# A change to a kernel

A Trainium2 kernel in Tile. Each change is traced through the code before it is run; then its result is given, and at the end why.

## The kernel

This version passes the check below. Parts that the changes do not touch are left out, as marked.

~~~python
# ... lines 1 to 3 stand in the diff
import concourse.tile as tile
from concourse import mybir
from concourse.bass import ts
from concourse.masks import make_identity
from concourse._compat import with_exitstack
F32 = mybir.dt.float32
BF16 = mybir.dt.bfloat16
I32 = mybir.dt.int32
U8 = mybir.dt.uint8
I8 = mybir.dt.int8
AF = mybir.ActivationFunctionType
OP = mybir.AluOpType
AX = mybir.AxisListType
PSUM = bass.MemoryType.PSUM
DRAM = bass.MemoryType.DRAM
P = 128
N = 4096
F = 512
NT = N // P
NB = 512
NBLK = N // NB
NJ = NB // P
FC = F // P
G = 2
MG = 8
HID = 1024
HC = HID // P
HF = F // 2
# ... lines 32 to 34 left out
HS = 8
DM = 64
HN = P // 2
GC = 6
GB = 7
KW = 512
FAR = -1e30
WIDE = 21
# ... lines 43 to 55 left out
class Part:
    def __init__(self, t, lo, hi, last):
        self.t, self.lo, self.hi, self.last = t, lo, hi, last
        top = t * P
        r = 3 if t == 0 else 1
        self.segs = []
        j = lo
        while j < hi:
            lim = min(hi, (j // 1024 + 1) * 1024)
# ... lines 65 to 83 left out
        room = lambda lam: math.ceil((lam + 4.2 * math.sqrt(lam)) / P)
        self.n = room(sum(lams))
        self.chunks = [min(room(lam), self.n) for lam in lams]
        self.blocks = max(self.chunks)
# ... lines 88 to 91 left out
        steps = math.ceil(self.n / GC)
        size = min(max(1, round(self.n / steps / 2)), GC // 2)
        for _ in range(steps - 1):
# ... lines 95 to 105 left out
    cuts = [0, 256, 1024, 2304, N]
# ... lines 107 to 109 left out
    def __init__(self, name, heads, dim, dest_first):
        self.name, self.heads, self.dim, self.dest_first = name, heads, dim, dest_first
        self.aug = heads > 1
        self.width = dim + 1 if self.aug else dim
# ... lines 114 to 131 left out
):
    nc = tc.nc
    st0 = Stage("l0", 8, 64, dest_first=False)
    st1 = Stage("l1", 8, 64, dest_first=True)
    st2 = Stage("l2", 1, 512, dest_first=True)
    const = ctx.enter_context(tc.tile_pool(name="const", bufs=1))
    dram = ctx.enter_context(tc.tile_pool(name="dram", bufs=1, space=DRAM))
# ... lines 139 to 147 left out
    for st in (st0, st1, st2):
        hs = st.heads
        st.h_d = dram.tile([N, hs * st.width], F32, name=f"h_{st.name}")
        st.d_row = dram.tile([hs * NT, P], F32, name=f"drow_{st.name}")
        st.u_row = dram.tile([hs * NT, P], F32, name=f"urow_{st.name}")
        st.v_row = dram.tile([hs * NT, P], F32, name=f"vrow_{st.name}")
        st.s = const.tile([P, hs, NT], F32, name=f"s_{st.name}")
        st.d = const.tile([P, hs, NT], F32, name=f"d_{st.name}")
        st.d2 = const.tile([P, hs, NT], F32, name=f"d2_{st.name}")
# ... lines 157 to 159 left out
    def load_projection(pool, st, w, a):
        hs, dm = st.heads, st.dim
        w_sb = pool.tile([P, FC, hs, dm], F32, name=f"w_{st.name}")
        for c in range(FC):
            nc.sync.dma_start(w_sb[:, c], w[:, ts(c, P), :].rearrange("k f o -> f k o"))
        wa = pool.tile([P, FC, 2, hs], F32, name=f"wa_{st.name}")
        with tc.tile_pool(name=f"wload_{st.name}", bufs=2) as wp:
            for side in range(2):
                ab = wp.tile([P, hs, dm], F32, name="ab")
                nc.sync.dma_start(ab, a[:, ts(side, dm)].partition_broadcast(P))
                at = side if st.dest_first else 1 - side
                for c in range(FC):
                    prod = wp.tile([P, hs, dm], F32, name="prod")
                    nc.vector.tensor_mul(prod, w_sb[:, c], ab)
                    nc.vector.tensor_reduce(wa[:, c, at, :], prod, AX.X, OP.add)
        return w_sb, wa
    def project(sb, ps, st, proj, src, t):
        w_sb, wa = proj
        hs, dm = st.heads, st.dim
        xt = sb.tile([P, FC, P], F32, name="xt")
        pt = ps.tile([P, FC, P], F32, name="pt")
# ... lines 181 to 183 left out
        ph = ps.tile([P, hs, dm], F32, name="ph")
# ... lines 185 to 199 left out
        for lo in range(0, total, P):
# ... lines 201 to 206 left out
    def row_shifts(st, first):
        hs = st.heads
        with tc.tile_pool(name=f"mx_{st.name}", bufs=1) as big, tc.tile_pool(
            name=f"mx2_{st.name}", bufs=2
        ) as sb, tc.tile_pool(name=f"mxp_{st.name}", bufs=2, space=PSUM) as ps:
# ... lines 212 to 226 left out
                    raw = sb.tile([P, N], I32, name="raw")
# ... lines 228 to 261 left out
        cs = pool.tile([P, w], F32, name="cs")
        step = w if w <= 512 else w // 2
        for lo in range(0, w, step):
# ... lines 265 to 272 left out
        tiles = []
# ... lines 274 to 331 left out
        hs, dm, w = st.heads, st.dim, st.width
# ... lines 333 to 381 left out
            xr = sb.tile([P, F], F32, name="xr")
            nc.sync.dma_start(xr, x[ts(b * NJ + j, P), :])
            nc.gpsimd.tensor_add(o[:, j, :], o[:, j, :], xr)
        tiles = [o[:, j, :] for j in range(NJ)]
# ... lines 386 to 391 left out
    with tc.tile_pool(name="pre1", bufs=1) as big, tc.tile_pool(name="pre", bufs=3) as sb, \
            tc.tile_pool(name="prep", bufs=2, space=PSUM) as ps:
        proj = load_projection(big, st0, w0, a0)
        for t in range(NT):
            xr = sb.tile([P, F], F32, name="xr")
            nc.sync.dma_start(xr, x[ts(t, P), :])
            project(sb, ps, st0, proj, xr, t)
    row_shifts(st0, first=True)
    heads_attention(st0, True, st1, (w1, a1), finish0)
    row_shifts(st1, first=False)
    heads_attention(st1, False, st2, (wo, ao), finish1)
    st = st2
    row_shifts(st, first=False)
    with tc.tile_pool(name="big_l2", bufs=1) as big, tc.tile_pool(name="sb_l2", bufs=2) as sb, \
            tc.tile_pool(name="wk_l2", bufs=2) as wk, \
            tc.tile_pool(name="acc_l2", bufs=1, space=PSUM) as pacc, \
            tc.tile_pool(name="ps_l2", bufs=1, space=PSUM) as ps:
# ... lines 409 to 428 left out
        cs = big.tile([P, FC], F32, name="cs")
        nc.vector.tensor_copy(cs, pcs)
        for b in range(NBLK):
# ... lines 432 to 471 left out
                xr = sb.tile([P, F], F32, name="xr")
# ... lines 473 to 480 left out
            tiles = [y[:, j, :] for j in range(NJ)]
# ... lines 482 to 502 left out
):
    nc = tc.nc
    pts = parts()
    for n, p in enumerate(pts):
        p.first = sum(q.n for q in pts[:n])
        p.at = sum(q.blocks for q in pts[:n])
    total = sum(p.n for p in pts)
    blocks_ = sum(p.blocks for p in pts)
    most = max(p.blocks for p in pts)
    longest = max(p.n for p in pts)
    kmax = max(p.k for p in pts)
    widest = max(sum(p.n for p in pts if p.t == t) for t in range(NT))
    const = ctx.enter_context(tc.tile_pool(name="sconst", bufs=1))
    dram = ctx.enter_context(tc.tile_pool(name="sdram", bufs=1, space=DRAM))
# ... lines 517 to 519 left out
    ident_b = const.tile([P, P], BF16, name="s_identb")
# ... lines 521 to 524 left out
    nc.gpsimd.memset(share, 1.0 / N)
    eps = const.tile([P, 1], F32, name="s_eps")
    nc.gpsimd.memset(eps, EPS)
    iota_n = const.tile([P, P], F32, name="iota_n")
    nc.gpsimd.iota(iota_n, [[1, P]], base=0, channel_multiplier=0, allow_small_or_imprecise_dtypes=True)
    half = const.tile([P, 2], F32, name="half")
    nc.gpsimd.memset(half, 0.0)
    for h in range(2):
        nc.gpsimd.memset(half[h * HN : (h + 1) * HN, h : h + 1], 0.5)
    idx = const.tile([P, total], I32, name="idx")
    nl = const.tile([P, total], F32, name="nl")
    hole = const.tile([P, total, 3], BF16, name="hole")
    nc.gpsimd.memset(hole, 0.0)
    s1 = const.tile([P, blocks_ * P], BF16, name="s1")
    class Stage2:
        def __init__(self, name, heads, dim, dest_first):
            self.name, self.heads, self.dim, self.dest_first = name, heads, dim, dest_first
            self.row = F + heads if heads > 1 else F + 2
            self.part = HF + heads // 2
            self.wide = HF + heads
            self.table = dram.tile([N + 1, self.row], F32, name=f"table_{name}")
            self.s = const.tile([P, NT, heads], F32, name=f"ss_{name}")
            self.s3 = const.tile([P, NT, 2, 3, heads], BF16, name=f"s3_{name}")
            self.xparts = const.tile([P, FC, NT], F32, name=f"xparts_{name}")
    st0 = Stage2("t0", 8, 64, dest_first=False)
# ... lines 550 to 556 stand in the diff
            for j in range(2):
                mine = st.w[:, c, j, :HF]
                if hs > 1:
                    nc.sync.dma_start(
                        mine.rearrange("p (k o) -> p k o", o=dm),
                        w[ts(j, hs // 2), ts(c, P), :].rearrange("k f o -> f k o"),
# ... lines 563 to 586 stand in the diff
            nc.tensor.transpose(pt[:, c, :], src[:, ts(c, P)], ident)
        xt = sb.tile([P, FC, P], F32, name="xt")
        for c in range(FC):
            nc.scalar.activation(
# ... lines 591 to 604 stand in the diff
        if hs == 1:
            nc.scalar.copy(hrow[:, 0:1], ones[:n])
        for j, ph in enumerate(halves):
            part = HF + hs // 2 if hs > 1 else HF + j
            at = j * st.part if hs > 1 else 1 + j * HF
            nc.scalar.copy(hrow[:, at : at + part], ph[:n, :part])
        nc.sync.dma_start(st.table[t * P : t * P + n, :], hrow)
        st.hrow = hrow
        if t < NT:
            for j, ph in enumerate(halves):
                m = hs // 2 if hs > 1 else 1 - j
                if m:
                    nc.scalar.copy(st.s[:, t, j * m : (j + 1) * m], ph[:, st.wide - m :])
    def split_s(sb, st, lo, n):
        shape = [P, n, 2, st.heads]
        s2 = sb.tile([P, 8, 2, HS], F32, name="s2")[:, :n, :, : st.heads]
        nc.vector.tensor_tensor(
            s2,
            st.s[:, lo : lo + n, None, :].to_broadcast(shape),
            half[:, None, :, None].to_broadcast(shape),
            op=OP.mult,
        )
        part = st.s3[:, lo : lo + n]
        nc.vector.tensor_copy(part[:, :, :, 0, :], s2)
        nc.vector.tensor_sub(s2, s2, part[:, :, :, 0, :])
        nc.vector.tensor_copy(part[:, :, :, 1, :], s2)
        nc.vector.tensor_sub(part[:, :, :, 2, :], s2, part[:, :, :, 1, :])
    def project_mean(sb, ps, st):
        mean = sb.tile([P, FC], F32, name="mean")
        nc.vector.tensor_reduce(mean, st.xparts, AX.X, OP.add)
        nc.vector.tensor_scalar_mul(mean, mean, 1.0 / N)
        project_out(sb, st, project_in(ps, st, lambda c: mean[:, c : c + 1], 1), NT, 1)
    def mean_of_all_but(pool, ps, st, t):
        rest = pool.tile([P, 2, FC], F32, name="rest_mean")
        for i, (lo, hi) in enumerate(((0, t), (t + 1, NT))):
# ... lines 640 to 645 left out
        halves = project_in(ps, st, lambda c: rest[:, 0, c : c + 1], 1)
# ... lines 647 to 649 left out
        for j, ph in enumerate(halves):
            part = HF + st.heads // 2 if st.heads > 1 else HF + j
# ... lines 652 to 655 left out
        lo = 0 if st.heads > 1 else 1
        mid = st.row // 2
        for a, b in ((lo, mid), (mid, st.row)):
            pm = ps.tile([P, st.wide], F32, name="ph")
# ... lines 660 to 662 left out
    def edge_constants(big):
        frac = big.tile([P, KW], BF16, name="frac")
# ... lines 665 to 668 left out
        places = big.tile([P, N // KW, P], BF16, name="places")
# ... lines 670 to 674 left out
        iota_e = big.tile([P, most * P], F32, name="iota_e")
        nc.gpsimd.iota(iota_e, [[1, most * P]], base=0, channel_multiplier=0, allow_small_or_imprecise_dtypes=True)
        iota_k = big.tile([P, longest, kmax], F32, name="iota_k")
        nc.gpsimd.iota(iota_k, [[-P, longest], [1, kmax]], base=0, channel_multiplier=0, allow_small_or_imprecise_dtypes=True)
        row1 = big.tile([P, 2], F32, name="row1")
        nc.gpsimd.iota(row1, [[0, 2]], base=1, channel_multiplier=1, allow_small_or_imprecise_dtypes=True)
# ... lines 681 to 684 left out
        own_b = big.tile([P, kmax + 2], BF16, name="own_b")
        nc.gpsimd.memset(own_b, 0.0)
        nc.gpsimd.tensor_copy(own_b[:, kmax:], own)
        before = big.tile([P, P], F32, name="before")
        nc.gpsimd.memset(before, 1.0)
        nc.gpsimd.affine_select(
            before, before, pattern=[[1, P]], compare_op=OP.is_gt, fill=0.0, base=0, channel_multiplier=-1
        )
        nc.gpsimd.memset(before[:HN, HN:], 0.0)
        after = big.tile([P, P], F32, name="after")
        nc.gpsimd.memset(after, -1.0)
        nc.gpsimd.affine_select(
            after, after, pattern=[[-1, P]], compare_op=OP.is_ge, fill=0.0, base=0, channel_multiplier=1
        )
        nc.gpsimd.tensor_copy(before[HN:, HN:], after[HN:, HN:])
        values = []
        for i, value in enumerate((-8192.0, 2.0**-14 - 1.0)):
            tile_ = big.tile([P, 1], F32, name=f"value{i}")
            nc.gpsimd.memset(tile_, value)
            values.append(tile_)
        def by_parts(name, of, rows=slice(0, P), rest=None):
            out_ = big.tile([P, len(pts)], F32, name=name)
            if rest is not None:
                nc.gpsimd.memset(out_, rest)
            v = 0
            while v < len(pts):
                e = v
                while e < len(pts) and of(pts[e]) == of(pts[v]):
                    e += 1
                nc.gpsimd.memset(out_[rows, v:e], float(of(pts[v])))
                v = e
            return out_
# ... lines 717 to 734 stand in the diff
        counts = big.tile([P, nv], F32, name="counts")
# ... lines 736 to 782 stand in the diff
            nc.scalar.activation(signs, lst, AF.Sign, bias=under, accum_out=balance)
            deg = degs[:, v : v + 1]
            nc.gpsimd.tensor_scalar(deg, balance, 0.5, k / 2, op0=OP.mult, op1=OP.add)
            sum_ = deg
            if p.lo > 0:
                nc.gpsimd.tensor_add(degsum, degsum, deg)
                sum_ = degsum
            elif not p.last:
                nc.gpsimd.tensor_copy(degsum, deg)
# ... lines 792 to 879 stand in the diff
        nc.vector.tensor_scalar(worst[:, 0:1], worst[:, 0:1], 1.0, None, op0=OP.is_ge)
# ... lines 881 to 888 stand in the diff
        nc.tensor.matmul(pf[:1], worst[:, 0:1], ones, start=True, stop=True)
        nc.vector.tensor_copy(flag, pf[:1])
    def blocks_in(p, lo, m):
        out = []
        for i in range(p.blocks):
            mine = [(g, c - lo) for g, c in enumerate((i, p.off + i)) if i < p.chunks[g] and lo <= c < lo + m]
            if len(mine) == 2:
                out.append((i, slice(0, 2), slice(mine[0][1], mine[1][1] + 1, p.off)))
            elif mine:
                g, c = mine[0]
                out.append((i, slice(g, g + 1), slice(c, c + 1)))
        return out
    class Unit:
        def __init__(self, t, runs, slots):
            self.t, self.runs, self.slots = t, runs, slots
            self.chunks = [c for first, n in runs for c in range(first, first + n)]
            self.n = len(self.chunks)
            self.first = self.last = False
        def cut(self, m):
            (first, n), = self.runs
            one = Unit(self.t, [(first, m)], [[k for k in slots if k < m] for slots in self.slots])
            two = Unit(self.t, [(first + m, n - m)], [[k - m for k in slots if k >= m] for slots in self.slots])
            one.first, two.last = self.first, self.last
            return [one, two]
        def pick(self, a, base=0):
            at = 0
            for first, n in self.runs:
                yield slice(at, at + n), a[:, first - base : first - base + n]
                at += n
# ... lines 918 to 930 left out
    class Attention:
        def __init__(self, st, gp, wk, pacc, ps):
            self.st, self.gp, self.wk, self.pacc, self.ps = st, gp, wk, pacc, ps
            self.s, self.ls, self.acc, self.den, self.seen = {}, {}, {}, {}, {}
# ... lines 935 to 945 left out
        def spread(self, t):
            st, hs = self.st, self.st.heads
            base, n = parts_of(t)[0].first, sum(p.n for p in parts_of(t))
            wide = n > WIDE
            for name, of in (("s", self.s), ("ls", self.ls)):
                of[t] = self.wk.tile(
# ... lines 952 to 1002 left out
                u.wp = self.ps.tile([P, GC, hs], F32, name="wp")
# ... lines 1004 to 1086 left out
        nc.scalar.activation(ex, o, AF.Relu, scale=-1.0)
        nc.scalar.activation(ex, ex, AF.Exp, scale=-1.0)
# ... lines 1089 to 1097 left out
        nc.scalar.activation(r, lg, AF.Exp, scale=-0.5)
# ... lines 1099 to 1104 left out
    def heads_layer(gp, wk, sb, pp, st, nxt, fetch, finish, clear):
        many = [t for i in range(8) for t in (1 + i, NT // 2 - 1 - i)][: NT // 2 - 1]
# ... lines 1107 to 1110 left out
        with tc.tile_pool(name=f"ha_{st.name}", bufs=2, space=PSUM, reuse_waits="tile") as pacc, \
                tc.tile_pool(name=f"hp_{st.name}", bufs=1, space=PSUM, reuse_waits="tile") as one, \
                tc.tile_pool(name=f"hq_{st.name}", bufs=2, space=PSUM, reuse_waits="tile") as ps, \
# ... lines 1114 to 1130 left out
            def norm(t, o, rest):
                rest()
                xt = turn_in(pp, ps, nxt, o, t)
# ... lines 1134 to 1150 left out
            ways, out_ = [], set()
            for i, u in enumerate(units):
                pos = order.index(u.t)
                spread = None
                if u.first and pos + 2 < NT:
# ... lines 1156 to 1158 left out
                if i + 1 < len(units):
                    at.weights(units[i + 1])
                if i == len(units) - 3:
                    mrow = mean_of_all_but(pp, ps, nxt, u.t)
                at.add(u)
                if i + GB < len(units):
                    at.gather(units[i + GB])
                run(split)
                run(rows)
                run(norm)
                if u.first and pos > 0:
                    ways.append((divide, order[pos - 1]))
                    run(divide)
                if spread:
                    spread()
            ways.append((divide, order[-1]))
            while ways:
                for of in (project, rows, split, norm, divide):
                    run(of)
                    if of is rows and len(out_) == NT:
                        finish_mean(ps, nxt, mrow)
    layers = ctx.enter_context(ExitStack())
    late = layers.enter_context(tc.tile_pool(name="late", bufs=1, side="right"))
# ... lines 1182 to 1208 stand in the diff
    pp = layers.enter_context(tc.tile_pool(name="lp", bufs=2, side="right", reuse_waits="tile"))
    more = layers.enter_context(tc.tile_pool(name="lg", bufs=GB - GT, side="right", reuse_waits="tile"))
    turns = [0]
    def gp():
        turns[0] += 1
        return (keep if (turns[0] - 1) % GB < GT else more).tile([P, GC, F + HS], F32, name="g")
    def fetch0(t):
        xr = sb.tile([P, F], F32, name="xr", bufs=3)
        nc.sync.dma_start(xr, x[ts(t, P), :])
        return xr
    def finish0(o, t, xr):
        nc.vector.tensor_add(o, o, xr)
        norm = layernorm(sb, o)
        def rest():
            norm()
            nc.sync.dma_start(x1_d[ts(t, P), :], o)
        return rest
    heads_layer(gp, wk, sb, pp, st0, st1, fetch0, finish0, True)
    heads_layer(gp, wk, sb, pp, st1, st2, lambda t: None, lambda o, t, _: elu(sb, o), False)
    layers.close()
    with tc.tile_pool(name="tb", bufs=1, side="right", reuse_waits="tile") as big, \
            tc.tile_pool(name="ta", bufs=2, space=PSUM, reuse_waits="tile") as pacc, \
            tc.tile_pool(name="tp", bufs=1, space=PSUM, reuse_waits="tile") as ps, tc.manual_schedule():
        few = NT - 12
        blocks = [[NT - 1, NT - 2], [NT - 3 - i for i in range(NJ)]]
        blocks += [[1 + b, few // 2 - b, few // 2 + 1 + b, few - b] for b in range(few // NJ)]
# ... lines 1235 to 1240 left out
        at = Attention(st2, lambda: keep.tile([P, GC, F + HS], F32, name="g"), wk, pacc, ps)
# ... lines 1242 to 1256 left out
        def turn(t, o):
# ... lines 1258 to 1263 left out
            pt = ps.tile([P, FC, P], F32, name="pt")
# ... lines 1265 to 1267 left out
            if j == nb - 1:
                per = HC // nb
# ... lines 1270 to 1291 left out
            xr = sb.tile([P, F], F32, name="xr", bufs=3)
# ... lines 1293 to 1309 left out
        for last, block in zip(blocks, blocks[1:]):
            chunks = sum(u.n for u in units if u.t in block)
            pace.update((t, 2 * len(last) / chunks) for t in block)
        due, folded = 0.0, None
        for i, u in enumerate(units):
            if i == 2:
                pb = ps.tile([P, HC], F32, name="pt")
# ... lines 1317 to 1359 left out
    full = nc.values_load(flag[0:1, 0:1], min_val=0, max_val=P, skip_runtime_bounds_check_because="a sum of 128 zeros and ones")
    with tc.If(full > 0):
        dense_path(tc, x, adj, adj_t, *rest)
def kernel(**inputs):
# ... lines 1364 to 1383 left out
    arrays, args = {}, []
    for name, a in host.items():
        a = np.ascontiguousarray(a)
        arrays[f"in_{name}_dram"] = a
        args.append(
            nc.dram_tensor(f"in_{name}_dram", a.shape, mybir.dt.from_np(a.dtype), kind="ExternalInput").ap()
# ... lines 1390 to 1395 left out
~~~

## The check

Each version is built for the chip and then run in the instruction-level simulator with its race detector on. The run must end, and the outputs must be finite and agree with the reference within bounds. A version can fail by a data race, a semaphore race, a deadlock, NaN or inf, wrong values, a read of memory that it has not written, or a refusal by the build. The simulator fills memory that was never written with NaN and refuses most reads of bytes that still belong to an earlier tile. Tile gives a tile its slot at its first write; tiles of one tag take their slots in the order in which the code first writes them, while other ready work may be reordered; a deadlock over slots is found when the kernel is built.

## Change 1, to the kernel above

~~~diff
--- before.py
+++ after.py
@@ -1,3 +1,5 @@
+import heapq
+import itertools
 import math
 from contextlib import ExitStack
 import concourse.bass as bass
@@ -550,7 +552,7 @@
     st1 = Stage2("t1", 8, 64, dest_first=True)
     st2 = Stage2("t2", 1, 512, dest_first=True)
     x1_d = dram.tile([N, F], F32, name="sx1_d")
-    def load_projection(pool, st, w, a):
+    def load_projection(pool, sb, st, w, a):
         hs, dm = st.heads, st.dim
         st.w = pool.tile([P, FC, 2, st.wide], F32, name=f"sw_{st.name}")
         for c in range(FC):
@@ -563,24 +565,27 @@
                     )
                 else:
                     nc.sync.dma_start(mine, w[0, ts(c, P), ts(j, HF)])
-        with tc.tile_pool(name=f"swload_{st.name}", bufs=2) as wp:
-            for side in range(2):
-                ab = wp.tile([P, hs, dm], F32, name="sab")
-                nc.sync.dma_start(ab, a[:, ts(side, dm)].partition_broadcast(P))
-                d = (side == 1) == st.dest_first
-                for c in range(FC):
-                    prod = wp.tile([P, 2, HF], F32, name="sprod")
-                    nc.gpsimd.tensor_mul(
-                        prod, st.w[:, c, :, :HF], ab.rearrange("p h d -> p (h d)").rearrange("p (j f) -> p j f", j=2)
-                    )
-                    if hs > 1:
-                        at = HF if d else HF + hs // 2
-                        nc.vector.tensor_reduce(
-                            st.w[:, c, :, at : at + hs // 2],
-                            prod.rearrange("p j (h d) -> p j h d", d=dm), AX.X, OP.add,
-                        )
-                    else:
-                        nc.vector.tensor_reduce(st.w[:, c, int(d), HF:], prod, AX.XY, OP.add)
+        def products(side, c, ab):
+            prod = sb.tile([P, 2, HF], F32, name="sprod")
+            nc.gpsimd.tensor_mul(
+                prod, st.w[:, c, :, :HF], ab.rearrange("p h d -> p (h d)").rearrange("p (j f) -> p j f", j=2)
+            )
+            return lambda: sums(side, c, prod)
+        def sums(side, c, prod):
+            d = (side == 1) == st.dest_first
+            if hs > 1:
+                at = HF if d else HF + hs // 2
+                nc.vector.tensor_reduce(
+                    st.w[:, c, :, at : at + hs // 2],
+                    prod.rearrange("p j (h d) -> p j h d", d=dm), AX.X, OP.add,
+                )
+            else:
+                nc.vector.tensor_reduce(st.w[:, c, int(d), HF:], prod, AX.XY, OP.add)
+        for side in range(2):
+            ab = sb.tile([P, 8 * 64], F32, name="sab", bufs=1).rearrange("p (h d) -> p h d", d=dm)
+            nc.sync.dma_start(ab, a[:, ts(side, dm)].partition_broadcast(P))
+            for c in range(FC):
+                yield lambda: products(side, c, ab)
     def turn_in(sb, ps, st, src, t):
         pt = ps.tile([P, FC, P], F32, name="pt", tag="ph")
         for c in range(FC):
@@ -591,14 +596,13 @@
                 xt[:, c, :], pt[:, c, :], AF.Copy, accum_out=st.xparts[:, c, t : t + 1]
             )
         return xt
+    def project_half(ps, st, columns, j, n=P):
+        ph = ps.tile([P, st.wide], F32, name="ph")
+        for c in range(FC):
+            nc.tensor.matmul(ph[:n], columns(c), st.w[:, c, j], start=(c == 0), stop=(c == FC - 1))
+        return ph
     def project_in(ps, st, columns, n=P):
-        halves = []
-        for j in range(2):
-            ph = ps.tile([P, st.wide], F32, name="ph")
-            for c in range(FC):
-                nc.tensor.matmul(ph[:n], columns(c), st.w[:, c, j], start=(c == 0), stop=(c == FC - 1))
-            halves.append(ph)
-        return halves
+        return [project_half(ps, st, columns, j, n) for j in range(2)]
     def project_out(sb, st, halves, t, n=P):
         hs = st.heads
         hrow = sb.tile([P, F + HS], F32, name="hrow")[:n, : st.row]
@@ -717,18 +721,42 @@
         others = slice(HN, P)
         mids = by_parts("mids", lambda p: 0.5 - p.chunks[1] * P, others, 0.5)
         ends_at = by_parts("ends_at", lambda p: -p.n * P, others, 0.0)
-        return frac, places, iota_e, iota_k, row1, own_b, before, values, mids, ends_at, by_parts
-    def signs_of(sb, t, pieces=1):
-        raw = sb.tile([P, N], I32, name="raw", bufs=2)
-        sg = sb.tile([P, N], BF16, name="sg")
-        w = N // pieces
-        for i in range(pieces):
-            nc.sync.dma_start(raw[:, ts(i, w)], adj[ts(t, P), ts(i, w)])
-        for i in range(pieces):
-            nc.scalar.activation(sg[:, ts(i, w)], raw[:, ts(i, w)], AF.Sign)
-        return sg
-    def find_edges(big, sb, ps, pk, constants, sg, beside):
-        frac, places, iota_e, iota_k, row1, own_b, before, (less, under), mids, ends_at, by_parts = constants
+        rooms = {
+            "k": by_parts("room_k", lambda p: p.k - 0.5),
+            "n": by_parts("room_n", lambda p: p.chunks[0] * P),
+            "all": by_parts("room", lambda p: p.n * P),
+        }
+        nc.gpsimd.memset(rooms["n"][HN:], 2.0 * N * longest)
+        return frac, places, iota_e, iota_k, row1, own_b, before, values, mids, ends_at, rooms
+    class Clock:
+        def __init__(self):
+            self.now, self.due, self.count, self.spare, self.idle = 0.0, [], 0, 0.0, []
+        def later(self, delay, fn, *args):
+            self.count += 1
+            heapq.heappush(self.due, (self.now + delay, self.count, fn, args))
+        def tick(self, cost):
+            end = self.now + cost
+            self.spare = min(self.spare + 0.92 * cost, 2.5)
+            while True:
+                if self.due and self.due[0][0] <= end:
+                    at, _, fn, args = heapq.heappop(self.due)
+                    self.now = max(self.now, at)
+                    fn(*args)
+                elif self.idle and self.spare > 0 and self.idle[0][0] <= end:
+                    at, cost_, fn, args = self.idle.pop(0)
+                    self.now = max(self.now, at)
+                    self.spare -= cost_
+                    fn(*args)
+                else:
+                    break
+            self.now = end
+        def drain(self):
+            while self.due or self.idle:
+                self.spare = 1.0
+                self.tick(1.0)
+    HW = N // 2
+    def find_edges(big, sb, ps, pk, constants, clock, between):
+        frac, places, iota_e, iota_k, row1, own_b, before, (less, under), mids, ends_at, rooms = constants
         nv = len(pts)
         over = big.tile([P, 4, nv], F32, name="over")
         degs = big.tile([P, nv], F32, name="degs")
@@ -736,47 +764,54 @@
         starts = big.tile([P, nv], F32, name="starts")
         ends = big.tile([P, nv], F32, name="ends")
         degsum = big.tile([P, 1], F32, name="degsum")
-        places_of = []
-        for v, p in enumerate(pts):
-            t, k, c0, nch = p.t, p.k, p.first, p.n
-            if t > 0:
-                sg = signs_of(sb, t)
-            size = sum(8 * r for _, _, r in p.segs)
-            cand = sb.tile([P, size], F32, name="cand", bufs=1 if t == 0 else 2, tag="cand0" if t == 0 else "cand")
-            at = 0
+        heavy = [v for v, p in enumerate(pts) if p.t < 8]
+        light = [v for v, p in reversed(list(enumerate(pts))) if p.t >= 8]
+        turns_ = [light.pop(0)]
+        while heavy or light:
+            turns_ += heavy[:1] + light[:2]
+            heavy, light = heavy[1:], light[2:]
+        assert sorted(turns_) == list(range(nv))
+        tiles = []
+        for v in turns_:
+            if pts[v].t not in tiles:
+                tiles.append(pts[v].t)
+        windows = []
+        for v in turns_:
+            p = pts[v]
             for w0_ in range(p.lo // 1024 * 1024, p.hi, 1024):
-                a, b = max(w0_, p.lo), min(w0_ + 1024, p.hi)
-                key = pk.tile([P, 1024], F32, name="key")
-                for j in [a] + list(range((a // KW + 1) * KW, b, KW)):
-                    e, w = min(b, (j // KW + 1) * KW), j // KW
-                    out_ = key[:, j - w0_ : e - w0_]
-                    nc.tensor.matmul(out_, ident_b, sg[:, j:e], start=True, stop=False)
-                    nc.tensor.matmul(out_, places[:, w], frac[:, j - w * KW : e - w * KW], start=False, stop=True)
-                for j, n, r in p.segs:
-                    if not a <= j < b:
-                        continue
-                    part = key[:, j - w0_ : j - w0_ + n]
-                    for i in range(r):
-                        nc.vector.max(out=cand[:, at : at + 8], in_=part)
-                        if i < r - 1:
-                            left = sb.tile([P, 256], F32, name="left")[:, :n]
-                            nc.vector.match_replace(
-                                out=left, in_to_replace=cand[:, at : at + 8], in_values=part, imm_value=-1.0
-                            )
-                            part = left
-                        at += 8
-            r8 = 8 * p.segs[0][2]
-            skip = sum(n <= r8 for _, n, _ in p.segs)
-            last = cand.rearrange("p (s e) -> p s e", e=r8)[:, skip:, r8 - 1]
-            nc.vector.tensor_reduce(over[:, 0, v : v + 1], last, AX.X, OP.max)
-            lst = sb.tile([P, kmax], F32, name="lst")[:, :k]
-            for i in range(k // 8):
-                nc.vector.max(out=lst[:, ts(i, 8)], in_=cand)
-                if i < k // 8 - 1:
-                    nc.vector.match_replace(
-                        out=cand, in_to_replace=lst[:, ts(i, 8)], in_values=cand, imm_value=-1.0
-                    )
-            qs = sb.tile([P, kmax + 1], F32, name="qs")[:, : k + 1]
+                windows.append((v, w0_, max(w0_, p.lo), min(w0_ + 1024, p.hi)))
+        raws, sgs, keys = {}, {}, {}
+        def load(t, h, pieces=1):
+            raw = sb.tile([P, HW], I32, name="raw", bufs=4)
+            w = HW // pieces
+            for i in range(pieces):
+                nc.sync.dma_start(raw[:, ts(i, w)], adj[ts(t, P), h * HW + i * w : h * HW + (i + 1) * w])
+            raws[t, h] = raw
+        def sign(t, h, pieces=1):
+            raw = raws.pop((t, h))
+            name, bufs = ("sg0", 2) if t == 0 else ("sg", 4)
+            sg = sgs[t, h] = sb.tile([P, HW], BF16, name=name, bufs=bufs)
+            w = HW // pieces
+            for i in range(pieces):
+                nc.scalar.activation(sg[:, ts(i, w)], raw[:, ts(i, w)], AF.Sign)
+            if stream:
+                load(*stream.pop(0))
+        def fill(i):
+            if i >= len(windows):
+                return
+            v, w0_, a, b = windows[i]
+            key = keys[i] = pk.tile([P, 1024], F32, name="key")
+            for j in [a] + list(range((a // KW + 1) * KW, b, KW)):
+                e, w = min(b, (j // KW + 1) * KW), j // KW
+                out_ = key[:, j - w0_ : e - w0_]
+                sg = sgs[pts[v].t, j // HW]
+                nc.tensor.matmul(out_, ident_b, sg[:, j % HW : j % HW + e - j], start=True, stop=False)
+                nc.tensor.matmul(out_, places[:, w], frac[:, j - w * KW : e - w * KW], start=False, stop=True)
+            clock.spare -= 0.86 * (b - a) / 1024
+        def front(v, lst):
+            p = pts[v]
+            k = p.k
+            qs = sb.tile([P, kmax + 1], F32, name="qs", bufs=3)[:, : k + 1]
             nc.scalar.activation(qs[:, :k], lst, AF.Identity, bias=less, scale=8192.0)
             signs = sb.tile([P, kmax], F32, name="signs")[:, :k]
             balance = sb.tile([P, 1], F32, name="balance")
@@ -792,88 +827,165 @@
             if p.last:
                 mean = sb.tile([P, 3], F32, name="mean_of")
                 nc.gpsimd.tensor_scalar(mean[:, 0:1], sum_, 0.5, None, op0=OP.is_lt)
+                nc.gpsimd.tensor_add(counts[:, v : v + 1], deg, mean[:, 0:1])
                 nc.gpsimd.tensor_scalar(mean[:, 1:2], sum_, 0.5, None, op0=OP.is_gt)
                 nc.gpsimd.tensor_scalar(mean[:, 2:3], sum_, 0.5, float(N), op0=OP.is_lt, op1=OP.mult)
                 nc.gpsimd.tensor_mul(qs[:, 0:1], qs[:, 0:1], mean[:, 1:2])
                 nc.gpsimd.tensor_add(qs[:, 0:1], qs[:, 0:1], mean[:, 2:3])
-                nc.gpsimd.tensor_add(counts[:, v : v + 1], deg, mean[:, 0:1])
             else:
                 nc.gpsimd.tensor_copy(counts[:, v : v + 1], deg)
-            deg = counts[:, v : v + 1]
-            def place(v=v, p=p, k=k, c0=c0, nch=nch, qs=qs, deg=deg):
-                prs = ps.tile([P, 1], F32, name="prs", tag="small")
-                nc.tensor.matmul(prs, before, deg, start=True, stop=True)
-                nc.scalar.activation(qs[:, k:], prs, AF.Identity, bias=ends_at[:, v : v + 1], scale=-1.0)
-                lim = sb.tile([P, 1], F32, name="lim")
-                nc.gpsimd.tensor_sub(lim, deg, mids[:, v : v + 1])
-                first = starts[:, v : v + 1]
-                nc.scalar.activation(first, prs, AF.Identity, bias=mids[:, v : v + 1], scale=-1.0)
-                nc.scalar.activation(ends[:, v : v + 1], prs, AF.Identity, bias=lim)
-                wide = p.blocks * P
-                here = s1[:, p.at * P : p.at * P + wide]
-                sides = sb.tile([P, 2, most * P], BF16, name="sides")[:, :, :wide]
-                nc.scalar.activation(sides[:, 0], iota_e[:, :wide], AF.Sign, bias=first)
-                nc.scalar.activation(sides[:, 1], iota_e[:, :wide], AF.Sign, bias=ends[:, v : v + 1], scale=-1.0)
-                nc.gpsimd.tensor_add(here, sides[:, 0], sides[:, 1])
-                rhs = sb.tile([P, 2 * (kmax + 2)], BF16, name="rhs")[:, : 2 * (k + 2)].rearrange("p (h w) -> p h w", h=2)
-                rest = sb.tile([P, 2 * (kmax + 1)], BF16, name="rest")[:, : 2 * (k + 1)].rearrange("p (h w) -> p h w", h=2)
-                q2 = sb.tile([P, 2 * (kmax + 1)], F32, name="q2")[:, : 2 * (k + 1)].rearrange("p (h w) -> p h w", h=2)
-                shape = [P, 2, k + 1]
-                for h in range(2):
-                    nc.scalar.activation(rhs[:, h, : k + 1], qs, AF.Copy, scale=half[:, h : h + 1])
-                nc.gpsimd.tensor_mul(q2, qs[:, None, :].to_broadcast(shape), half[:, :, None].to_broadcast(shape))
-                nc.gpsimd.tensor_sub(rest, q2, rhs[:, :, : k + 1])
-                nc.gpsimd.tensor_copy(rhs[:, :, k + 1], row1)
-                per = 512 // (k + 2)
-                for lo in range(0, nch, per):
-                    m = min(per, nch - lo)
-                    pl = ps.tile([P, m, k + 2], F32, name="pl")
-                    nc.tensor.matmul(
-                        pl, ident_b, own_b[:, None, kmax - k :].to_broadcast([P, m, k + 2]), start=True, stop=False
+            lim = sb.tile([P, 1], F32, name="lim")
+            nc.gpsimd.tensor_sub(lim, counts[:, v : v + 1], mids[:, v : v + 1])
+            clock.later(2.2, middle, v, qs, lim)
+        def middle(v, qs, lim):
+            p = pts[v]
+            k = p.k
+            prs = ps.tile([P, 1], F32, name="prs", tag="small")
+            nc.tensor.matmul(prs, before, counts[:, v : v + 1], start=True, stop=True)
+            clock.spare -= 0.5
+            nc.scalar.activation(qs[:, k:], prs, AF.Identity, bias=ends_at[:, v : v + 1], scale=-1.0)
+            first = starts[:, v : v + 1]
+            nc.scalar.activation(first, prs, AF.Identity, bias=mids[:, v : v + 1], scale=-1.0)
+            nc.scalar.activation(ends[:, v : v + 1], prs, AF.Identity, bias=lim)
+            wide = p.blocks * P
+            here = s1[:, p.at * P : p.at * P + wide]
+            sides = sb.tile([P, 2, most * P], BF16, name="sides", bufs=1)[:, :, :wide]
+            nc.scalar.activation(sides[:, 0], iota_e[:, :wide], AF.Sign, bias=first)
+            nc.scalar.activation(sides[:, 1], iota_e[:, :wide], AF.Sign, bias=ends[:, v : v + 1], scale=-1.0)
+            rhs = sb.tile([P, 2 * (kmax + 2)], BF16, name="rhs", bufs=3)[:, : 2 * (k + 2)].rearrange("p (h w) -> p h w", h=2)
+            rest = sb.tile([P, 2 * (kmax + 1)], BF16, name="rest", bufs=3)[:, : 2 * (k + 1)].rearrange("p (h w) -> p h w", h=2)
+            q2 = sb.tile([P, 2 * (kmax + 1)], F32, name="q2")[:, : 2 * (k + 1)].rearrange("p (h w) -> p h w", h=2)
+            shape = [P, 2, k + 1]
+            for h in range(2):
+                nc.scalar.activation(rhs[:, h, : k + 1], qs, AF.Copy, scale=half[:, h : h + 1])
+            nc.gpsimd.tensor_mul(q2, qs[:, None, :].to_broadcast(shape), half[:, :, None].to_broadcast(shape))
+            nc.gpsimd.tensor_copy(rhs[:, :, k + 1], row1)
+            nc.gpsimd.tensor_add(here, sides[:, 0], sides[:, 1])
+            nc.gpsimd.tensor_sub(rest, q2, rhs[:, :, : k + 1])
+            per = 512 // (k + 2)
+            clock.later(1.8 + 4.5e-3 * wide, back, v, rhs, rest, list(range(0, p.n, per)), per)
+        def back(v, rhs, rest, los, per):
+            p = pts[v]
+            k, c0, nch, lo = p.k, p.first, p.n, los[0]
+            m = min(per, nch - lo)
+            pl = ps.tile([P, m, k + 2], F32, name="pl")
+            nc.tensor.matmul(
+                pl, ident_b, own_b[:, None, kmax - k :].to_broadcast([P, m, k + 2]), start=True, stop=False
+            )
+            last = None
+            for block, groups, chunks in blocks_in(p, lo, m):
+                for of, w in ((rhs, k + 2), (rest, k + 1)):
+                    if last:
+                        nc.tensor.matmul(*last, start=False, stop=False)
+                    clock.spare -= 0.14
+                    last = pl[:, chunks, :w], s1[:, ts(p.at + block, P)], of[:, groups, :w]
+            nc.tensor.matmul(*last, start=False, stop=True)
+            cs = slice(c0 + lo, c0 + lo + m)
+            nc.scalar.copy(nl[:, cs], pl[:, :, k + 1])
+            nc.gpsimd.tensor_scalar(hole[:, cs, 0], nl[:, cs], -0.5, FAR, op0=OP.is_lt, op1=OP.mult)
+            kk = None
+            if k >= 100:
+                kk = sb.tile([P, longest], F32, name="kk")[:, :m]
+                nc.scalar.copy(kk, pl[:, :, k])
+            clock.later(1.6, pick, v, rhs, rest, los, per, pl, kk)
+        def pick(v, rhs, rest, los, per, pl, kk):
+            p = pts[v]
+            k, c0, nch, lo = p.k, p.first, p.n, los[0]
+            m = min(per, nch - lo)
+            cs = slice(c0 + lo, c0 + lo + m)
+            src = sb.tile([P, longest], F32, name="src")[:, :m]
+            sel = sb.tile([P, 512], F32, name="sel", bufs=1)[:, : m * k].rearrange("p (m k) -> p m k", k=k)
+            if kk is None:
+                shape = [P, m, k]
+                nc.vector.tensor_tensor(
+                    sel, iota_k[:, lo : lo + m, :k], pl[:, :, k : k + 1].to_broadcast(shape), op=OP.is_equal
+                )
+                nc.vector.tensor_tensor(sel, sel, pl[:, :, :k], op=OP.mult)
+                nc.vector.tensor_reduce(src, sel, AX.X, OP.add)
+                cost = 0.2 + 2.6e-3 * m * k
+            else:
+                for c in range(m):
+                    nc.vector.scalar_tensor_tensor(
+                        sel[:, c], iota_k[:, lo + c, :k], kk[:, c : c + 1], pl[:, c, :k],
+                        op0=OP.is_equal, op1=OP.mult, accum_out=src[:, c : c + 1],
                     )
-                    last = None
-                    for block, groups, chunks in blocks_in(p, lo, m):
-                        for of, w in ((rhs, k + 2), (rest, k + 1)):
-                            if last:
-                                nc.tensor.matmul(*last, start=False, stop=False)
-                            last = pl[:, chunks, :w], s1[:, ts(p.at + block, P)], of[:, groups, :w]
-                    nc.tensor.matmul(*last, start=False, stop=True)
-                    cs = slice(c0 + lo, c0 + lo + m)
-                    nc.scalar.copy(nl[:, cs], pl[:, :, k + 1])
-                    nc.gpsimd.tensor_scalar(hole[:, cs, 0], nl[:, cs], -0.5, FAR, op0=OP.is_lt, op1=OP.mult)
-                    src = sb.tile([P, longest], F32, name="src")[:, :m]
-                    sel = sb.tile([P, 512], F32, name="sel")[:, : m * k].rearrange("p (m k) -> p m k", k=k)
-                    if k < 100:
-                        shape = [P, m, k]
-                        nc.vector.tensor_tensor(
-                            sel, iota_k[:, lo : lo + m, :k], pl[:, :, k : k + 1].to_broadcast(shape), op=OP.is_equal
-                        )
-                        nc.vector.tensor_tensor(sel, sel, pl[:, :, :k], op=OP.mult)
-                        nc.vector.tensor_reduce(src, sel, AX.X, OP.add)
-                    else:
-                        kk = sb.tile([P, longest], F32, name="kk")[:, :m]
-                        nc.scalar.copy(kk, pl[:, :, k])
-                        for c in range(m):
-                            nc.vector.scalar_tensor_tensor(
-                                sel[:, c], iota_k[:, lo + c, :k], kk[:, c : c + 1], pl[:, c, :k],
-                                op0=OP.is_equal, op1=OP.mult, accum_out=src[:, c : c + 1],
+                cost = 0.35 * m
+            past = sb.tile([P, longest], F32, name="past")[:, :m]
+            nc.gpsimd.tensor_scalar(past, nl[:, cs], -0.5, 2.0 * N, op0=OP.is_lt, op1=OP.mult)
+            nc.gpsimd.tensor_add(past, past, src)
+            nc.gpsimd.tensor_copy(idx[:, cs], past)
+            busy[0] += cost
+            if los[1:]:
+                clock.later(0.4, back, v, rhs, rest, los[1:], per)
+        busy = [0.0]
+        def tick(cost):
+            clock.tick(cost + busy[0])
+            busy[0] = 0.0
+        signed = []
+        for g, (v, _, a, _) in enumerate(windows):
+            if (pts[v].t, a // HW) not in [x[1:] for x in signed]:
+                signed.append((g, pts[v].t, a // HW))
+        stream = [x[1:] for x in signed]
+        cuts = [4, 2]
+        for j in range(4):
+            load(*stream.pop(0), *cuts[j : j + 1])
+        for j in range(2):
+            sign(*signed.pop(0)[1:], cuts[j])
+        between(-1)
+        while signed[0][0] <= 3:
+            sign(*signed.pop(0)[1:])
+        fill(0)
+        fill(1)
+        i = 0
+        for n, v in enumerate(turns_):
+            p = pts[v]
+            k = p.k
+            size = sum(8 * r for _, _, r in p.segs)
+            many = p.t == 0
+            cand = sb.tile([P, size], F32, name="cand", bufs=1 if many else 2, tag="cand0" if many else "cand")
+            at = 0
+            while i < len(windows) and windows[i][0] == v:
+                _, w0_, a, b = windows[i]
+                key = keys.pop(i)
+                for j, n_, r in p.segs:
+                    if not a <= j < b:
+                        continue
+                    part = key[:, j - w0_ : j - w0_ + n_]
+                    for q in range(r):
+                        nc.vector.max(out=cand[:, at : at + 8], in_=part)
+                        tick(0.09 + n_ / 960)
+                        if q < r - 1:
+                            left = sb.tile([P, 256], F32, name="left")[:, :n_]
+                            nc.vector.match_replace(
+                                out=left, in_to_replace=cand[:, at : at + 8], in_values=part, imm_value=-1.0
                             )
-                    past = sb.tile([P, longest], F32, name="past")[:, :m]
-                    nc.gpsimd.tensor_scalar(past, nl[:, cs], -0.5, 2.0 * N, op0=OP.is_lt, op1=OP.mult)
-                    nc.gpsimd.tensor_add(past, past, src)
-                    nc.gpsimd.tensor_copy(idx[:, cs], past)
-            places_of.append(place)
-            if len(places_of) > 1:
-                places_of.pop(0)()
-            if v == 0:
-                beside(-1)
-            if p.last:
-                beside(t)
-        places_of.pop(0)()
-        nc.vector.tensor_tensor(over[:, 1], degs, by_parts("room_k", lambda p: p.k - 0.5), op=OP.is_gt)
-        groups = by_parts("room_n", lambda p: p.chunks[0] * P)
-        nc.gpsimd.memset(groups[HN:], 2.0 * N * longest)
-        nc.vector.tensor_tensor(over[:, 2], ends, groups, op=OP.is_gt)
+                            part = left
+                            tick(0.21 + n_ / 960)
+                        at += 8
+                fill(i + 2)
+                i += 1
+                while signed and signed[0][0] <= i + 3:
+                    sign(*signed.pop(0)[1:])
+            r8 = 8 * p.segs[0][2]
+            skip = sum(n_ <= r8 for _, n_, _ in p.segs)
+            last = cand.rearrange("p (s e) -> p s e", e=r8)[:, skip:, r8 - 1]
+            nc.vector.tensor_reduce(over[:, 0, v : v + 1], last, AX.X, OP.max)
+            tick(0.1)
+            lst = sb.tile([P, kmax], F32, name="lst")[:, :k]
+            for q in range(k // 8):
+                nc.vector.max(out=lst[:, ts(q, 8)], in_=cand)
+                if q < k // 8 - 1:
+                    nc.vector.match_replace(
+                        out=cand, in_to_replace=lst[:, ts(q, 8)], in_values=cand, imm_value=-1.0
+                    )
+                    tick(0.3 + size / 480)
+                else:
+                    tick(0.1 + size / 960)
+            front(v, lst)
+            between(n)
+        clock.drain()
+        nc.vector.tensor_tensor(over[:, 1], degs, rooms["k"], op=OP.is_gt)
+        nc.vector.tensor_tensor(over[:, 2], ends, rooms["n"], op=OP.is_gt)
         nc.vector.tensor_scalar(over[:, 3], starts, 0.75, None, op0=OP.is_gt)
         worst = big.tile([P, 2], F32, name="worst")
         nc.vector.tensor_reduce(worst[:, 0:1], over, AX.XY, OP.max)
@@ -881,8 +993,8 @@
         pt = ps.tile([P, nv], F32, name="pt_n", tag="small")
         nc.tensor.matmul(pt[:1], ones, counts, start=True, stop=True)
         full = big.tile([1, nv], F32, name="full")
-        nc.vector.tensor_tensor(full, pt[:1], by_parts("room", lambda p: p.n * P)[:1], op=OP.is_gt)
-        nc.gpsimd.memset(worst[:, 1:2], 0.0)
+        nc.vector.tensor_tensor(full, pt[:1], rooms["all"][:1], op=OP.is_gt)
+        nc.vector.memset(worst[:, 1:2], 0.0)
         nc.vector.tensor_reduce(worst[:1, 1:2], full, AX.X, OP.max)
         nc.vector.tensor_add(worst[:, 0:1], worst[:, 0:1], worst[:, 1:2])
         pf = ps.tile([P, 1], F32, name="prs", tag="small")
@@ -1182,27 +1294,58 @@
     with ExitStack() as pools:
         big = pools.enter_context(tc.tile_pool(name="eb", bufs=1))
         sb = pools.enter_context(tc.tile_pool(name="es", bufs=2))
-        sg0 = signs_of(sb, 0, 8)
-        constants = edge_constants(big)
         ps = pools.enter_context(tc.tile_pool(name="ep", bufs=1, space=PSUM))
         pp = pools.enter_context(tc.tile_pool(name="eq", bufs=2, space=PSUM))
         pk = pools.enter_context(tc.tile_pool(name="ek", bufs=2, space=PSUM))
-        def beside(t):
-            if t < 0:
-                load_projection(big, st0, w0, a0)
-                return
-            xr = sb.tile([P, F], F32, name="xr")
-            nc.sync.dma_start(xr, x[ts(t, P), :])
+        pools.enter_context(tc.manual_schedule())
+        constants = edge_constants(big)
+        clock = Clock()
+        def weigh(steps):
+            def step(after):
+                if after:
+                    after()
+                make = next(steps, None)
+                after = make and make()
+                if after:
+                    clock.later(gap[0], step, after)
+            step(None)
+        gap = [1.4]
+        def turn0(t, xr):
             xt = turn_in(sb, pp, st0, xr, t)
-            project_out(sb, st0, project_in(pp, st0, lambda c: xt[:, c, :]), t)
+            clock.idle.insert(0, (clock.now + 2.0, 1.95, one0, (t, xt)))
+        def one0(t, xt):
+            a_ = project_half(pp, st0, lambda c: xt[:, c, :], 0)
+            clock.idle.insert(0, (clock.now + 1.0, 1.95, two0, (t, xt, a_)))
+        def two0(t, xt, a_):
+            b_ = project_half(pp, st0, lambda c: xt[:, c, :], 1)
+            ask0(t + 2)
+            clock.later(1.5, out0, t, a_, b_)
+        def out0(t, a_, b_):
+            project_out(sb, st0, [a_, b_], t)
             if t % 8 == 7:
-                split_s(sb, st0, t - 7, 8)
-            if t == 8:
-                load_projection(late, st1, w1, a1)
-            if t == 16:
-                load_projection(late, st2, wo, ao)
-        find_edges(big, sb, ps, pk, constants, sg0, beside)
-        project_mean(sb, pp, st0)
+                clock.later(0.5, split_s, sb, st0, t - 7, 8)
+            if t == NT - 1:
+                clock.later(0.5, project_mean, sb, pp, st0)
+        def ask0(t):
+            if t < NT:
+                xr = sb.tile([P, F], F32, name="xr")
+                nc.sync.dma_start(xr, x[ts(t, P), :])
+                clock.idle.append((clock.now + 3.0, 1.2, turn0, (t, xr)))
+        def between(n):
+            if n < 0:
+                clock.w0 = load_projection(big, sb, st0, w0, a0)
+                first = next(clock.w0)
+                clock.w0 = itertools.chain([first], clock.w0)
+            if n == 0:
+                weigh(clock.w0)
+                clock.later(12.5, ask0, 0)
+                clock.later(12.5, ask0, 1)
+            if n == 14:
+                gap[0] = 4.0
+                weigh(load_projection(late, sb, st1, w1, a1))
+            if n == 24:
+                weigh(load_projection(late, sb, st2, wo, ao))
+        find_edges(big, sb, ps, pk, constants, clock, between)
     keep = ctx.enter_context(tc.tile_pool(name="lk", bufs=GT, reuse_waits="tile"))
     wk = ctx.enter_context(tc.tile_pool(name="lw", bufs=3, reuse_waits="tile"))
     sb = ctx.enter_context(tc.tile_pool(name="ls", bufs=2, reuse_waits="tile"))
~~~

### Trace

1. Hunks in order.
 - Imports `heapq`, `itertools`.
 - `load_projection` becomes a generator. `sab` (bufs=1) and `sprod` (bufs 2) move into `es`.
 - `project_in` is split into `project_half`, tag `ph`.
 - `by_parts` results become `rooms`. `Clock` is added and `signs_of` goes.
 - `find_edges` is reordered over `turns_`. `raw` and `sg` become half-width with bufs=4, and `sg0` has bufs=2. `front`, `middle`, `back` and `pick` replace `place`. `qs`, `rhs` and `rest` get bufs=3; `sides` and `sel` get 1.
 - `counts` is written earlier, and one memset moves to VectorE.
 - The driver uses `manual_schedule`, `weigh`, and `ask0`/`turn0`/`one0`/`two0`/`out0`.

2. Generator closures. `yield lambda: products(side, c, ab)` binds late. In `step`, `make = next(steps, None)` is followed by `after = make and make()` before the generator moves on, so side, c and ab are current. For w0, `first = next(clock.w0)` runs at n=-1 and `chain([first], ...)` returns it before the generator advances: side 0, c 0. `sums` closes over the parameters of `products`. These bindings are right.

3. `sab` with one slot. Side 1's `ab` is created by the `next` after products(0,3) was called, so every reader of side 0 comes earlier. Could two generators overlap? w0 has eight products 1.4 apart and its last sum lands at 11.2 after turn 0. st1 starts after turn 14 with gap 4.0 and ends 32 later; st2 starts after turn 24. A full-width turn scans 4096 columns, 4096/960 = 4.3 plus 0.09 for each max, so four such turns cover more than half the 32 and ten exceed it. The mix holds two light turns in three. No overlap.

4. Does `st0.w` exist before projection? `ask0` is due at 12.5, and `turn0` is eligible 3.0 later. The last `sums` is at 11.2. `one0` comes later still, so the weights are written before the matmuls read them. `drain` finishes everything due, so `late` weights exist before the layers.

5. PSUM banks. `ep`: `small` and `pl`, 2. `eq`: `ph` x 2, 2. `ek`: key is 1024 fp32, 4 KiB, 2 banks x 2 = 4. The total is 8, which is all of PSUM. In `fill`, each matmul piece stops at or before the next multiple of 512 (`min(b, (j // KW + 1) * KW)`), so no piece crosses a bank.

6. Signs and windows. If the first light part is full width, its windows are 0..3, with signs at g=0 and g=2, both issued before `between(-1)`; the next sign is at g=4. `fill(i + 2)` is followed by `i += 1` and signing up to i+3, so window w is signed before `fill(w)`. For example, after window 0, i becomes 1 and g=4 is signed, while `fill(4)` runs only after window 2. `stream` and `signed` share one order, so `raws.pop` finds its entry. `load` follows the sign that frees a raw slot. Tile 0, whose halves live over several turns, has its own `sg0` with 2 slots. A half of another tile spans two full windows, so a lookahead of about three windows needs fewer than 4 slots. Whether tiles 1 to 7 have several parts is left out.

7. Parts of one tile out of sequence. `degsum` is copied when lo is 0 and not last, then added. Interleaved light parts with lo 0 and last touch only `deg`. `heavy` keeps order. `counts` for a last part is now added before `qs` changes, and it reads only deg and mean[:,0], so the values are the same.

8. `pl` has one slot and `pick` comes 1.6 after `back`. Could `back(v')` fall between them? PE would then wait for `pick(v)` on VectorE. VectorE's ops before that pick need key windows whose matmuls are mostly queued ahead of the blocked one: while window i is scanned, `fill(i + 1)` is already queued, and a window costs over 1 at 1024 columns, against the 1.6. `kk` for v was copied in `back(v)`. VectorE likely reaches the pick and no cycle forms. Narrow windows of tile 0 are followed by a long list merge, which gives the same slack.

9. `qs` lives from front to middle, 2.2; `lim` likewise with 2 slots, and a turn takes longer than that. `prs` is read wholly inside `middle`. `rhs` and `rest` last until the final `back`, and three slots span three turns.

10. `ph`, two slots: `pt` in `turn0`, `a_` in `one0`, `b_` in `two0`, read by ScalarE in `out0`, 1.5 later. Can `turn0(t+1)` be emitted before `out0(t)`? Then `pt` would need a slot held by `a_`, and ScalarE's `xt` copies would stand ahead of the `hrow` copies that free it. The Trainium skill ("PSUM — Partial Sum Buffer") states that the ScalarE queue is strict FIFO, so that would be a cycle.
 - When `two0` waits on spare, a tick L raises spare to at most 0.92L. After -1.95, the next positive spare is at least 2.12 after `two0`, later than 1.5. This case closes.
 - When `two0` waits on time, let s be spare at `one0`. `turn0(t+1)` comes (3.9 - s)/0.92 later without fills, and `out0` at 2.5. It is safe for s up to 1.6. One fill (-0.86) raises that to about 2.46.
 - In steady state `turn0` starts at small spare. With 0.3, s is 0.3 - 1.2 + 1.84 = 0.94: safe.

11. The first chain can start with spare near the cap 2.5. If it falls in a long merge without fills, s can exceed 1.6. Whether it does depends on `k` and `segs` of the first part of tile 0, which are left out.

12. Drain. Each tick resets spare to 1.0. With several tiles left, an offset over 0.5 in the tick lets `turn0` precede `out0`. Whether several tiles remain also depends on unseen sizes. The constants 12.5, 1.95 and 2.5 do not settle it.

13. xr: `ask0(t+2)` comes after `turn0(t)` read its tile, so two slots serve. `split_s` and `project_mean` run 0.5 after `out0`, with `split_s` first by count. `project_mean` takes two `ph` slots once all others are read.

14. Space. raw stays 32 KiB. sg goes from 16 to 24 KiB. `sides` and `sel` each lose a slot, `sab` likewise. The total cannot be formed. The vector memset of fp32 SBUF is legal.

15. Weighing. Data flow, closures, banks and sign order close. The riskiest access is `pt` in the `ph` slots, closed in steady state by `clock.later(1.5, out0, ...)` against cost 1.95; the start and the drain leave a real chance of a slot deadlock. No printed line makes it certain, so a pass is the likelier forecast, with deadlock second.

Verdict before the run: it passes the check (chance of passing: 62 in 100).

### Result

The version deadlocked.

~~~text
DeadlockException: Deadlock detected!
Tile pt_5084 (needed by I-5085, InstMatmult from kernel.py::592) is waiting for a slot of tag 'ph' of pool 'eq' (bufs=2); all of that tag's slots are held by ph_5072, ph_5077.
If the tiles on a line above must be live at the same time, raise bufs= for their tag or give some of them another tag.
  line 1535, in kernel: with tile.TileContext(nc) as tc:
~~~

## Trying a fix

Step 12 found it: `pt_5084` is `turn0(t + 1)`'s tile, and `ph_5072` and `ph_5077` are `a_` and `b_`, whose readers stand in the later `out0(t)`. A repair can order those two calls; the head of `clock.idle` does it without another PSUM slot.

~~~diff
--- before.py
+++ after.py
@@ -1320,5 +1320,5 @@
             b_ = project_half(pp, st0, lambda c: xt[:, c, :], 1)
             ask0(t + 2)
-            clock.later(1.5, out0, t, a_, b_)
+            clock.idle.insert(0, (clock.now + 1.5, 0.0, out0, (t, a_, b_)))
         def out0(t, a_, b_):
             project_out(sb, st0, [a_, b_], t)
~~~

`tick` takes only the head of `idle`, so `out0(t)` now precedes every later `turn0`, in the drain too, and no third `ph` tile is wanted early. The delay stays at least 1.5, the cost is zero and PSUM stays at 8 banks. `out0` may now wait for spare, which shifts later calls a little. A `pl` order at the end, or a numeric fault behind the deadlock, remains the risk. Chance of passing: 77 in 100.

The patched version passed the check.

The run confirms that ordering `out0(t)` ahead of `turn0(t + 1)` removes the deadlock; it cannot tell which tick held it, and the patched version was not run on a chip. The patch cures the fault for the check. It gives up the firing of `out0` by time alone: that call now also waits for positive spare. Appending `turn0` for `t + 1` only inside `out0` would also order the two calls.

## Why change 1 failed

Under `manual_schedule` each engine's instructions stand in emission order, so here the last reads of at least one of the two held `ph` tiles must be emitted before ScalarE's copies of the next `pt`. The rule comes from the message and the code. Before the change, `beside` called `turn_in`, `project_in` and `project_out` in one go, so no later tile's transposes were emitted between the halves and their copies.

On a chip. The build stops while the instructions are being ordered, so no program exists and nothing reaches a chip.

The trace in hindsight. Step 12 reached the place, saying an offset over 0.5 "lets `turn0` precede `out0`", but did not run a second tile. The message's numbers leave no VectorE scan between the two halves and the next transpose, so the place is very likely `drain`. Each unit tick there starts with spare 1.0 + 0.92 = 1.92, and one half costs 1.95. If `two0` runs at fraction f of its tick, `out0` falls in the next tick only when f <= 0.5. A round that survives starts the next tile half a tick later, so f then exceeds 0.5, apart from the exact edge f = 0. A few remaining tiles nearly force the fault, yet step 15 still favoured a pass.

Step 10 treated spare as continuous: "the next positive spare is at least 2.12 after `two0`". `tick` credits `0.92 * cost` before its loop, and an item whose time has passed runs at the tick's start, so 2.12 is no bound on that time. Where `two0` runs at the start of its tick, the order still holds while the debt stands, because the tick that pays it off ends at least 2.12 later and `tick` pops `due` before `idle`. Where items of `due` run first in that tick, `self.now` has already moved on when `two0` sets the time of `out0`, and the margin shrinks by that much, so the case is not closed there either. `drain` resets spare to 1.0, which wipes out that debt, and there the argument fails.

Step 8 closed the single `pl` slot with elapsed-time estimates. The patch leaves that slot alone and the patched version passes, so the order it builds does not lock there. The high spare at the first chain in step 11 concerns the same pair of calls, which the patched version orders whatever the spare.

To carry over. When a hand-made clock orders emission under a manual schedule, check that, when all slots of a tag are held, the last reader of a tile that holds one is emitted ahead of all work on its engine that waits, directly or through another engine, for the new tile, and that this does not rest merely on a delay. Run the drain loop by hand for two consecutive tiles with its own credit reset.
